# A change to a kernel

A Trainium2 kernel in Tile for eight cores. Each change is traced through the code before it is run; then its result is given, and at the end why.

## The inputs

From the reference program:

~~~python
kernel_name = 'mk_prb_d1_jaxref_r8_fab4a4'
_drawn_inputs = setup_float32
def setup_float32(seed: int=0):
    np.random.seed(seed)
    _w = jnp.asarray
    def _L0_attn_setup():
        import jax, jax.numpy as jnp
        import numpy as np
        EPS = 1e-08
        GROUPS = 128
        def log_g(x):
            return jnp.where(x >= 0, jnp.log(jax.nn.relu(x) + 0.5 + EPS), -jax.nn.softplus(-x) + EPS)
        def grouped_linear(x, W):
            B, S, D = x.shape
            G = W.shape[0]
            xg = x.reshape(B, S, G, D // G)
            y = jnp.einsum('bsgi,goi->bsgo', xg, W)
            return y.reshape(B, S, -1)
        def parallel_scan_log(log_coeffs, log_values):
            a_star = jnp.cumsum(log_coeffs + EPS, axis=1)
            log_h0_plus_b_star = jax.lax.cumlogsumexp(log_values - a_star, axis=1)
            return jnp.exp(a_star + log_h0_plus_b_star)
        key = jax.random.key(0)
        k_x, k_f, k_i, k_h = jax.random.split(key, 4)
        B, S, D, H = (4, 1024, 128, 128)
        din_g, dout_g = (D // GROUPS, H // GROUPS)
        fan_in = din_g
        bound = 1.0 / np.sqrt(fan_in)
        x_t = jax.random.normal(k_x, (B, S, D), dtype=jnp.float32)
        Wf = jax.random.uniform(k_f, (GROUPS, dout_g, din_g), jnp.float32, -bound, bound)
        Wi = jax.random.uniform(k_i, (GROUPS, dout_g, din_g), jnp.float32, -bound, bound)
        Wh = jax.random.uniform(k_h, (GROUPS, dout_g, din_g), jnp.float32, -bound, bound)
        return {'x_t': x_t, 'Wf': Wf, 'Wi': Wi, 'Wh': Wh}
    _L0_attn_in = _L0_attn_setup()
    def _L0_ffn_setup():
        import jax, jax.numpy as jnp
        import numpy as np
        TOP_K = 2
        key = jax.random.key(0)
        ks = jax.random.split(key, 5)
        B, T, D, F, E = (4, 256, 128, 512, 8)
        s = 0.02
        return {'x': jax.random.normal(ks[0], (B, T, D), jnp.float32), 'gate_w': jax.random.normal(ks[1], (D, E), jnp.float32) * s, 'w1': jax.random.normal(ks[2], (E, D, F), jnp.float32) * s, 'w3': jax.random.normal(ks[3], (E, D, F), jnp.float32) * s, 'w2': jax.random.normal(ks[4], (E, F, D), jnp.float32) * s}
    _L0_ffn_in = _L0_ffn_setup()
    _d = {'L0_attn_x_t': _L0_attn_in['x_t'], 'L0_attn_Wf': _L0_attn_in['Wf'], 'L0_attn_Wi': _L0_attn_in['Wi'], 'L0_attn_Wh': _L0_attn_in['Wh'], 'L0_ffn_gate_w': _L0_ffn_in['gate_w'], 'L0_ffn_w1': _L0_ffn_in['w1'], 'L0_ffn_w3': _L0_ffn_in['w3'], 'L0_ffn_w2': _L0_ffn_in['w2']}
    _x0 = _d['L0_attn_x_t']
    _d['L0_attn_x_t'] = jax.random.normal(jax.random.fold_in(jax.random.key(0), 1), (8, 256, 128), dtype=_x0.dtype)
    del _x0
    return _d
def setup_float32(seed=0):
    import zlib
    import numpy as np
    out = dict(_drawn_inputs(seed))
    spreads = {}
    factors = {'L0_ffn_gate_w': 8.0,
     'L0_ffn_w1': 8.0,
     'L0_ffn_w3': 8.0,
     'L0_ffn_w2': 8.0,
     'L0_attn_Wf': 6.197,
     'L0_attn_Wi': 5.353}
    for name, (base, spread) in spreads.items():
        noise = np.random.default_rng([zlib.crc32(name.encode()), seed]).standard_normal(out[name].shape)
        drawn = base * np.exp(spread * noise) if base else spread * noise
        out[name] = jnp.asarray(drawn.astype(out[name].dtype))
    for name, factor in factors.items():
        out[name] = (out[name] * factor).astype(out[name].dtype)
    return out
def setup_inputs():
    return {k: jnp.asarray(v).astype(jnp.bfloat16) for k, v in setup_float32(0).items()}
~~~

## The kernel

This version passes the check below.

~~~python
import concourse.bass as bass
import concourse.tile as tile
from concourse import mybir
from concourse import replica_groups as rg
from concourse.libnrt import PhysicalAddress
FP32 = mybir.dt.float32
BF16 = mybir.dt.bfloat16
ALU = mybir.AluOpType
ACTF = mybir.ActivationFunctionType
AX = mybir.AxisListType
ET = mybir.EngineType
B, S, D, E, F = 8, 256, 128, 8, 512
LN_EPS = 1e-5
EPS = 1e-8
C = 96
def input_shard_spec():
    return {"L0_attn_x_t": (("core_a", "core_b", "hbm"), None, None)}
def kernel(tc, ins, outs):
    nc = tc.nc
    with (
        tc.tile_pool(name="const", bufs=1) as cp,
        tc.tile_pool(name="work", bufs=1) as wp,
        tc.tile_pool(name="rot", bufs=4) as rp,
        tc.tile_pool(name="ps_m", bufs=1, space=bass.MemoryType.PSUM) as ps_m,
        tc.tile_pool(name="ps_1", bufs=2, space=bass.MemoryType.PSUM) as ps_1,
        tc.tile_pool(name="ps_3", bufs=2, space=bass.MemoryType.PSUM) as ps_3,
        tc.tile_pool(name="ps_y", bufs=2, space=bass.MemoryType.PSUM) as ps_y,
        tc.tile_pool(name="ps_o", bufs=1, space=bass.MemoryType.PSUM) as ps_o,
    ):
        body(tc, nc, ins, outs[0], cp, wp, rp, ps_m, ps_1, ps_3, ps_y, ps_o)
def body(tc, nc, ins, out, cp, wp, rp, ps_m, ps_1, ps_3, ps_y, ps_o):
    x = ins["L0_attn_x_t"]
    V, A, G, T = nc.vector, nc.scalar, nc.gpsimd, nc.tensor
    ordered = tc.manual_schedule(engines={ET.PE, ET.Activation, ET.DVE, ET.Pool, ET.SP})
    ordered.__enter__()
    x_sb = cp.tile([128, 2, D], BF16, name="x_sb")
    nc.sync.dma_start(out=x_sb[:], in_=x[0].rearrange("(p j) d -> p j d", j=2))
    g_sb = cp.tile([128, E], BF16, name="g_sb")
    A.dma_start(out=g_sb[:], in_=ins["L0_ffn_gate_w"][:, :])
    A.preload_act_table_set("natural_log_exp_and_others")
    wb = cp.tile([128, 2], BF16, name="wb")
    wa = cp.tile([128, 4], FP32, name="wa")
    wn = cp.tile([128, 1], FP32, name="wn")
    A.dma_start(out=wb[:, 0:1], in_=ins["L0_attn_Wf"].rearrange("g o i -> g (o i)"))
    nc.sync.dma_start(out=wb[:, 1:2], in_=ins["L0_attn_Wi"].rearrange("g o i -> g (o i)"))
    G.dma_start(out=wa[:, 2:3], in_=ins["L0_attn_Wh"].rearrange("g o i -> g (o i)"))
    w1 = cp.tile([128, E, F], BF16, name="w1")
    w3 = cp.tile([128, E, F], BF16, name="w3")
    w2 = cp.tile([128, E, 4, D], BF16, name="w2")
    for e0 in range(0, E, 2):
        sl = slice(e0, e0 + 2)
        nc.sync.dma_start(out=w1[:, sl, :], in_=ins["L0_ffn_w1"][sl].rearrange("e d f -> d e f"))
        nc.sync.dma_start(out=w3[:, sl, :], in_=ins["L0_ffn_w3"][sl].rearrange("e d f -> d e f"))
        nc.sync.dma_start(
            out=w2[:, sl, :, :], in_=ins["L0_ffn_w2"][sl].rearrange("e (p c) d -> p e c d", c=4)
        )
    warm = cp.tile([128, 512], BF16, name="warm")
    V.memset(warm[:], 0.0)
    ones = cp.tile([128, 128], BF16, name="ones")
    V.memset(ones[:], 1.0)
    eps_c = cp.tile([128, 1], FP32, name="eps_c")
    V.memset(eps_c[:], LN_EPS)
    rep = cp.tile([128, 2, 8], FP32, name="rep")
    V.memset(rep[:], 3.0e38)
    every = cp.tile([128, 8, S], BF16, name="every")
    V.memset(every[:], 0.0)
    ident = cp.tile([128, 128], BF16, name="ident")
    G.memset(ident[:], 0.0)
    G.affine_select(
        out=ident[:], in_=ident[:], compare_op=ALU.not_equal, fill=1.0,
        base=0, pattern=[[-1, 128]], channel_multiplier=1,
    )
    upper = cp.tile([128, 128], BF16, name="upper")
    G.affine_select(
        out=upper[:], in_=ones[:], compare_op=ALU.is_ge, fill=0.0,
        base=0, pattern=[[1, 128]], channel_multiplier=-1,
    )
    slot_i = cp.tile([128, C], mybir.dt.int32, name="slot_i")
    G.iota(slot_i[:], pattern=[[1, C]], base=1, channel_multiplier=0)
    slot = cp.tile([128, C], BF16, name="slot")
    G.tensor_copy(out=slot[:], in_=slot_i[:])
    cc_cm = tc.collective(
        replica_groups=[list(range(8))], shared_outs=[every[:]], sems=1
    )
    cc = cc_cm.__enter__()
    def warmup(k, w=512):
        wps = ps_1.tile([128, 512], FP32, name="wps", tag="h1")
        for _ in range(k):
            T.matmul(wps[:, :w], lhsT=warm[:, :128], rhs=warm[:, :w], start=True, stop=True)
    warmup(4)
    st = wp.tile([128, 2, 6], FP32, name="st")
    mv = wp.tile([128, 2, 2], FP32, name="mv")
    for j in range(2):
        V.bn_stats(out=st[:, j, :], in_=x_sb[:, j, :])
    for j in range(2):
        V.bn_aggr(out=mv[:, j, :], in_=st[:, j, :])
    xT_ps = ps_m.tile([128, 2, 128], BF16, name="xT_ps", tag="m")
    for j in range(2):
        T.transpose(xT_ps[:, j, :], x_sb[:, j, :], ident[:])
    lg_ps = ps_y.tile([128, 3, E], FP32, name="lg_ps", tag="y")
    T.matmul(lg_ps[:, 2, :], lhsT=ones[:], rhs=g_sb[:], start=True, stop=True)
    o_ps = ps_o.tile([128, 2, D], FP32, name="o_ps")
    T.matmul(o_ps[:], lhsT=ident[:], rhs=x_sb[:], start=True, stop=False, skip_group_check=True)
    warmup(1)
    warmup(1, 192)
    xT = wp.tile([128, 2, 128], BF16, name="xT")
    A.copy(out=xT[:], in_=xT_ps[:])
    gc = wp.tile([128, E], FP32, name="gc")
    V.scalar_tensor_tensor(
        out=gc[:], in0=lg_ps[:, 2, :], scalar=-1.0 / D, in1=g_sb[:], op0=ALU.mult, op1=ALU.add
    )
    rstd = wp.tile([128, 2], FP32, name="rstd")
    lnv = wp.tile([128, 2], FP32, name="lnv")
    A.activation(out=lnv[:], in_=mv[:, :, 1], func=ACTF.Ln, bias=eps_c[:])
    A.activation(out=rstd[:], in_=lnv[:], func=ACTF.Exp, scale=-0.5)
    G.tensor_copy(out=wa[:, 0:2], in_=wb[:])
    G.tensor_scalar(out=wn[:], in0=wa[:, 2:3], scalar1=-1.0, scalar2=None, op0=ALU.mult)
    G.tensor_scalar(out=wa[:, 3:4], in0=wa[:, 2:3], scalar1=0.5, scalar2=None, op0=ALU.mult)
    gh = wp.tile([128, E], BF16, name="gh")
    V.tensor_copy(out=gh[:], in_=gc[:])
    gl = wp.tile([128, E], BF16, name="gl")
    V.tensor_tensor(out=gl[:], in0=gc[:], in1=gh[:], op=ALU.subtract)
    for j in range(2):
        T.matmul(lg_ps[:, j, :], lhsT=xT[:, j, :], rhs=gh[:], start=True, stop=False)
        T.matmul(lg_ps[:, j, :], lhsT=xT[:, j, :], rhs=gl[:], start=False, stop=True)
    warmup(1, 320)
    xn = wp.tile([128, 2, D], BF16, name="xn")
    xnT_ps = ps_y.tile([128, 2, 128], BF16, name="xnT_ps", tag="y")
    for j in range(2):
        V.tensor_scalar(
            out=xn[:, j, :], in0=x_sb[:, j, :], scalar1=mv[:, j, 0:1],
            scalar2=rstd[:, j : j + 1], op0=ALU.subtract, op1=ALU.mult,
        )
        T.transpose(xnT_ps[:, j, :], xn[:, j, :], ident[:])
    warmup(4)
    z = lg_ps[:, 0:2, :]
    t8 = wp.tile([128, 2, 8], FP32, name="t8")
    for j in range(2):
        V.max(out=t8[:, j, :], in_=z[:, j, :])
    V.tensor_copy(out=rep[:, :, 0:2], in_=t8[:, :, 0:2])
    ar = wp.tile([128, 2, E], FP32, name="ar")
    V.tensor_tensor(
        out=ar[:], in0=z, in1=t8[:, :, 0:1].to_broadcast([128, 2, E]), op=ALU.subtract
    )
    xnT = wp.tile([128, 2, 128], BF16, name="xnT")
    V.tensor_copy(out=xnT[:], in_=xnT_ps[:])
    xa = xnT[:].rearrange("d j p -> d (j p)")
    V.tensor_tensor(
        out=ar[:], in0=ar[:], in1=rstd[:].unsqueeze(2).to_broadcast([128, 2, E]), op=ALU.mult
    )
    ex = wp.tile([128, 2, E], FP32, name="ex")
    A.activation(out=ex[:], in_=ar[:], func=ACTF.Exp)
    ab = wp.tile([128, 2, S], FP32, name="ab")
    pp = wp.tile([128, 2, S], BF16, name="pp")
    for k in range(2):
        V.tensor_scalar(
            out=pp[:, k, :], in0=xa, scalar1=wa[:, k : k + 1], scalar2=-40.0,
            op0=ALU.mult, op1=ALU.max,
        )
        A.activation(out=ab[:, k, :], in_=pp[:, k, :], func=ACTF.Exp, scale=-1.0)
    uu = wp.tile([128, 2, S], FP32, name="uu")
    for k in range(2):
        G.tensor_scalar(
            out=uu[:, k, :], in0=xa, scalar1=wa[:, k : k + 1], scalar2=-40.0,
            op0=ALU.mult, op1=ALU.min,
        )
    G.tensor_tensor(out=uu[:, 0, :], in0=uu[:, 0, :], in1=uu[:, 1, :], op=ALU.subtract)
    zr = wp.tile([128, 2, E], FP32, name="zr")
    for j in range(2):
        V.match_replace(
            out=zr[:, j, :], in_to_replace=rep[:, j, :], in_values=z[:, j, :], imm_value=3.0e38
        )
    A.activation(out=ab[:], in_=ab[:], func=ACTF.Ln, bias=1.0)
    A.preload_act_table_set("silu_and_others")
    pairs = lambda ap: ap.rearrange("p j (g k) -> p g j k", k=2)
    mk = wp.tile([128, 4, 2, 2], BF16, name="mk")
    V.tensor_tensor(out=mk[:], in0=pairs(zr[:]), in1=pairs(z), op=ALU.is_gt)
    pos_ps = ps_m.tile([128, 24], FP32, name="pos_ps", tag="m")
    pv = pos_ps[:, 0:16].rearrange("p (g j k) -> p g j k", g=4, j=2)
    nv = pos_ps[:, 16:24].rearrange("p (g k) -> p g k", g=4)
    T.matmul(pv[:, :, 0, :], lhsT=upper[:], rhs=mk[:, :, 0, :], start=True, stop=True)
    T.matmul(pv[:, :, 1, :], lhsT=upper[:], rhs=mk[:, :, 1, :], start=True, stop=False)
    T.matmul(pv[:, :, 1, :], lhsT=ones[:], rhs=mk[:, :, 0, :], start=False, stop=True)
    for j in range(2):
        T.matmul(nv, lhsT=ones[:], rhs=mk[:, :, j, :], start=j == 0, stop=j == 1)
    warmup(2)
    exm = wp.tile([128, 4, 2, 2], FP32, name="exm")
    den = wp.tile([128, 2], FP32, name="den")
    rden = wp.tile([128, 2], FP32, name="rden")
    V.tensor_tensor(out=exm[:], in0=pairs(ex[:]), in1=mk[:], op=ALU.mult)
    posm = wp.tile([128, 16, 2], BF16, name="posm")
    V.tensor_tensor(
        out=posm[:], in0=pos_ps[:, 0:16].unsqueeze(2).to_broadcast([128, 16, 2]),
        in1=mk[:].rearrange("p g j k -> p (g j k)").unsqueeze(2).to_broadcast([128, 16, 2]),
        op=ALU.mult,
    )
    P = wp.tile([128, 4, 2, 2, C], BF16, name="P")
    Pw = wp.tile([128, 4, 2, 2, C], BF16, name="Pw")
    wi = wp.tile([128, 16, 2], BF16, name="wi")
    slots = slot[:].rearrange("p (s d) -> p s d", d=2).unsqueeze(1).to_broadcast([128, 4, C // 2, 2])
    def per_slot(t, g):
        return t[:, g].rearrange("p j k (s d) -> p (j k) s d", d=2)
    def per_token(t, g):
        return t[:, 4 * g : 4 * g + 4, :].unsqueeze(2).to_broadcast([128, 4, C // 2, 2])
    def choose(g):
        V.tensor_tensor(out=per_slot(P, g), in0=slots, in1=per_token(posm, g), op=ALU.is_equal)
    def weigh(g, eng):
        eng.tensor_tensor(
            out=per_slot(Pw, g), in0=per_slot(P, g), in1=per_token(wi, g), op=ALU.mult
        )
    xg = wp.tile([128, E, C], BF16, name="xg")
    PT = wp.tile([128, E, 2, 128], BF16, name="PT")
    xg_pss, PT_pss = {}, {}
    def gather(g, pool, tag):
        xg_ps = xg_pss[g] = pool.tile([128, 2, C], FP32, name="xg_ps", tag=tag)
        for j in range(2):
            T.matmul(xg_ps[:], lhsT=xn[:, j, :], rhs=P[:, g, j], start=j == 0, stop=j == 1)
    def gather_out(g, eng, k0=0, k1=2):
        (eng.copy if eng is A else eng.tensor_copy)(
            out=xg[:, 2 * g + k0 : 2 * g + k1, :], in_=xg_pss[g][:, k0:k1, :]
        )
    def flip(g):
        PT_ps = PT_pss[g] = ps_m.tile([128, 2, 2, 128], BF16, name="PT_ps", tag="m")
        for k in range(2):
            for j in range(2):
                T.transpose(PT_ps[:C, k, j, :], Pw[:, g, j, k, :], ident[:])
    def flip_out(g, eng):
        (eng.copy if eng is A else eng.tensor_copy)(
            out=PT[:C, 2 * g : 2 * g + 2], in_=PT_pss[g][:C]
        )
    h1s, h3s, s1s, hhs = {}, {}, {}, {}
    ys = {}
    def mm1(e):
        h1 = h1s[e] = ps_1.tile([128, 4, C], FP32, name="h1", tag="h1")
        for c in range(4):
            T.matmul(h1[:, c, :], lhsT=w1[:, e, c::4], rhs=xg[:, e, :], start=True, stop=True)
    def mm3(e):
        h3 = h3s[e] = ps_3.tile([128, 4, C], FP32, name="h3", tag="h3")
        for c in range(4):
            T.matmul(h3[:, c, :], lhsT=w3[:, e, c::4], rhs=xg[:, e, :], start=True, stop=True)
    def silu(e):
        s1 = s1s[e] = rp.tile([128, 4, C], BF16, name="s1", tag="s1")
        A.activation(out=s1[:], in_=h1s[e][:], func=ACTF.Silu)
    def mult(e):
        hh = hhs[e] = rp.tile([128, 4, C], BF16, name="hh", tag="hh")
        V.tensor_tensor(out=hh[:], in0=s1s[e][:], in1=h3s[e][:], op=ALU.mult)
    def mm2(e):
        y_ps = ys[e] = ps_y.tile([128, D], FP32, name="y_ps", tag="y")
        for c in range(4):
            T.matmul(
                y_ps[:C], lhsT=hhs[e][:, c, :], rhs=w2[:, e, c, :],
                start=c == 0, stop=c == 3, skip_group_check=True,
            )
    y_sb = wp.tile([128, E, D], BF16, name="y_sb")
    def y_out(e):
        A.copy(out=y_sb[:C, e, :], in_=ys[e][:C])
    def scatter(e):
        for j in range(2):
            T.matmul(
                o_ps[:, j, :], lhsT=PT[:C, e, j, :], rhs=y_sb[:C, e, :], start=False,
                stop=False, skip_group_check=True,
            )
    cnt_i = wp.tile([128, 1], mybir.dt.int32, name="cnt_i")
    V.reduce_max(out=cnt_i[:], in_=nv, axis=AX.XY)
    choose(0)
    gather(0, ps_y, "y")
    V.reduce_sum(out=den[:], in_=exm[:].rearrange("p g j k -> p j g k"), axis=AX.XY)
    choose(1)
    gather(1, ps_y, "y")
    V.reciprocal(out=rden[:], in_=den[:])
    def weights(j):
        V.tensor_scalar(
            out=wi[:].rearrange("p (g j k) d -> p g j k d", g=4, j=2)[:, :, j],
            in0=exm[:, :, j, :].unsqueeze(3).to_broadcast([128, 4, 2, 2]),
            scalar1=rden[:, j : j + 1], scalar2=None, op0=ALU.mult,
        )
    gather_out(0, V, 0, 1)
    gather_out(0, V, 1, 2)
    choose(2)
    gather_out(1, V)
    weights(0)
    weights(1)
    th = wp.tile([128, 2, S], FP32, name="th")
    tt = wp.tile([128, 2, S], FP32, name="tt")
    hm = wp.tile([128, S], FP32, name="hm")
    t1 = wp.tile([128, S], FP32, name="t1")
    fs = wp.tile([128, 128, 2], FP32, name="fs")
    vs = wp.tile([128, 128, 2], FP32, name="vs")
    hs = wp.tile([128, S], BF16, name="hs")
    e1 = 1.0 + EPS
    jp = lambda ap: ap.rearrange("d (j p) -> d p j", j=2)
    def attention(step):
        if step == 8:
            G.tensor_tensor(out=tt[:, 0, :], in0=ab[:, 0, :], in1=ab[:, 1, :], op=ALU.subtract)
        if step == 1:
            G.tensor_tensor(out=tt[:, 0, :], in0=tt[:, 0, :], in1=uu[:, 0, :], op=ALU.subtract)
        if step == 0:
            A.activation(out=tt[:, 1, :], in_=xa, func=ACTF.Relu, scale=wn[:])
        if step == 2:
            A.activation(out=hm[:], in_=xa, func=ACTF.Relu, scale=wa[:, 3:4])
        if step == 3:
            A.activation(out=th[:, 0, :], in_=tt[:, 0, :], func=ACTF.Tanh, scale=0.5)
            G.tensor_scalar(out=t1[:], in0=th[:, 0, :], scalar1=1.0, scalar2=None, op0=ALU.add)
            G.tensor_scalar(
                out=fs[:], in0=jp(th[:, 0, :]), scalar1=-0.5 * e1, scalar2=0.5 * e1,
                op0=ALU.mult, op1=ALU.add,
            )
        if step == 9:
            A.activation(out=th[:, 1, :], in_=tt[:, 1, :], func=ACTF.Tanh, scale=-0.5)
        if step == 4:
            V.scalar_tensor_tensor(
                out=hm[:], in0=th[:, 1, :], scalar=0.25, in1=hm[:], op0=ALU.mult, op1=ALU.add
            )
        if step == 5:
            V.scalar_tensor_tensor(
                out=vs[:], in0=jp(hm[:]), scalar=0.25 * (1.0 + 2 * EPS), in1=jp(t1[:]),
                op0=ALU.add, op1=ALU.mult,
            )
        if step == 6:
            V.tensor_tensor_scan(
                out=hs[:], data0=fs[:].rearrange("d p j -> d (p j)"),
                data1=vs[:].rearrange("d p j -> d (p j)"), initial=0.0,
                op0=ALU.mult, op1=ALU.add,
            )
        if step == 7:
            for j in range(2):
                T.matmul(
                    o_ps[:, j, :], lhsT=hs[:, j::2], rhs=ident[:], start=False, stop=False,
                    skip_group_check=True,
                )
    def overflow():
        with tc.If(n_max > C):
            posq = wp.tile([128, 2, E], FP32, name="posq")
            wiq = wp.tile([128, 2, E], FP32, name="wiq")
            p1 = wp.tile([128, 2, 2, C], BF16, name="p1")
            un = lambda t: t[:, :, 0].rearrange("p (g j k) -> p g j k", g=4, j=2)
            G.tensor_copy(out=pairs(posq[:]), in_=un(posm))
            G.tensor_copy(out=pairs(wiq[:]), in_=un(wi))
            with tc.For_i(1, -(-S // C)) as _:
                G.tensor_scalar(out=posq[:], in0=posq[:], scalar1=-float(C), scalar2=None, op0=ALU.add)
                with tc.For_i(0, E) as e:
                    ee = bass.ds(e, 1)
                    for j in range(2):
                        G.tensor_scalar(
                            out=p1[:, 0, j, :], in0=slot[:], scalar1=posq[:, j, ee], scalar2=None,
                            op0=ALU.is_equal,
                        )
                        G.tensor_scalar(
                            out=p1[:, 1, j, :], in0=p1[:, 0, j, :], scalar1=wiq[:, j, ee],
                            scalar2=None, op0=ALU.mult,
                        )
                    q_ps = ps_y.tile([128, C], FP32, name="q_ps", tag="y")
                    for j in range(2):
                        T.matmul(
                            q_ps[:], lhsT=xn[:, j, :], rhs=p1[:, 0, j, :], start=j == 0, stop=j == 1
                        )
                    xq = rp.tile([128, C], BF16, name="xq", tag="xq")
                    A.copy(out=xq[:], in_=q_ps[:])
                    q1 = ps_y.tile([128, 4, C], FP32, name="q1", tag="y")
                    q3 = ps_y.tile([128, 4, C], FP32, name="q3", tag="y")
                    for w, q in ((w1, q1), (w3, q3)):
                        for c in range(4):
                            T.matmul(
                                q[:, c, :], lhsT=w[:, ee, c::4].rearrange("d o f -> d (o f)"),
                                rhs=xq[:], start=True, stop=True,
                            )
                    sq = rp.tile([128, 4, C], FP32, name="sq", tag="sq")
                    A.activation(out=sq[:], in_=q1[:], func=ACTF.Silu)
                    vq = rp.tile([128, 4, C], FP32, name="vq", tag="vq")
                    A.copy(out=vq[:], in_=q3[:])
                    hq = rp.tile([128, 4, C], BF16, name="hq", tag="hq")
                    G.tensor_tensor(out=hq[:], in0=sq[:], in1=vq[:], op=ALU.mult)
                    qy = ps_y.tile([128, D], FP32, name="qy", tag="y")
                    for c in range(4):
                        T.matmul(
                            qy[:C], lhsT=hq[:, c, :],
                            rhs=w2[:, ee, c, :].rearrange("p o d -> p (o d)"),
                            start=c == 0, stop=c == 3, skip_group_check=True,
                        )
                    yq = rp.tile([128, D], BF16, name="yq", tag="y")
                    A.copy(out=yq[:C], in_=qy[:C])
                    t_ps = ps_y.tile([128, 2, 128], BF16, name="t_ps", tag="y")
                    for j in range(2):
                        T.transpose(t_ps[:C, j, :], p1[:, 1, j, :], ident[:])
                    tq = rp.tile([128, 2, 128], BF16, name="tq", tag="tq")
                    A.copy(out=tq[:C], in_=t_ps[:C])
                    for j in range(2):
                        T.matmul(
                            o_ps[:, j, :], lhsT=tq[:C, j, :], rhs=yq[:C], start=False,
                            stop=False, skip_group_check=True,
                        )
    n_max = nc.values_load(cnt_i[0:1, 0:1])
    attention(8)
    mm1(0)
    mm3(0)
    mm1(1)
    mm3(1)
    gather(2, ps_m, "m")
    overflow()
    silu(0)
    silu(1)
    weigh(0, G)
    attention(1)
    gather_out(2, A)
    mm1(2)
    silu(2)
    mult(0)
    mm1(3)
    silu(3)
    mm3(2)
    mm2(0)
    y_out(0)
    attention(0)
    attention(2)
    mult(1)
    weigh(1, G)
    flip(0)
    mult(2)
    choose(3)
    weigh(2, G)
    weigh(3, G)
    mm3(3)
    mm2(1)
    flip_out(0, V)
    mult(3)
    mm1(4)
    silu(4)
    y_out(1)
    mm3(4)
    mm2(2)
    gather(3, ps_m, "m")
    gather_out(3, A)
    mult(4)
    mm1(5)
    silu(5)
    y_out(2)
    attention(3)
    mm3(5)
    flip(1)
    flip_out(1, V)
    mm2(3)
    mult(5)
    mm1(6)
    silu(6)
    attention(9)
    y_out(3)
    flip(2)
    flip_out(2, V)
    scatter(0)
    mm3(6)
    mult(6)
    attention(4)
    mm2(4)
    mm1(7)
    silu(7)
    y_out(4)
    scatter(1)
    flip(3)
    flip_out(3, A)
    mm3(7)
    mm2(5)
    y_out(5)
    mult(7)
    attention(5)
    attention(6)
    scatter(2)
    scatter(3)
    mm2(6)
    y_out(6)
    mm2(7)
    y_out(7)
    scatter(4)
    scatter(5)
    scatter(6)
    attention(7)
    scatter(7)
    ordered.__exit__(None, None, None)
    fin = wp.tile([128, 2, D], BF16, name="fin")
    A.copy(out=fin[:], in_=o_ps[:])
    nc.sync.dma_start(out=out[0].rearrange("(p j) d -> p j d", j=2), in_=fin[:])
    fin2 = fin[:].rearrange("p j d -> p (j d)")
    for arm in tc.SwitchCoreId([ET.Pool], n=128):
        r = arm.logical % 8
        base = arm.logical - r
        here = arm.pa.phys
        dst = rg.logical_to_physical_core_id(base, arm.node_id_4)
        if r != 0:
            pa = PhysicalAddress.from_phys(dst)
            cc.remote_dma(
                every[:, r, :], fin2, remote_sem=cc.sems[0], pid=pa.pnc,
                routing_id=pa.rid, dma_engine_mask=rg.get_dma_mask_from_physical(here, dst),
            )
        else:
            cc.wait_entry_barrier(synchronizes=[])
            total = sum(
                bin(rg.get_dma_mask_from_physical(
                    rg.logical_to_physical_core_id(base + q, arm.node_id_4), here)).count("1")
                for q in range(1, 8)
            )
            cc.wait_inc(cc.sems[0], total, acquire=[every[:]])
    cc_cm.__exit__(None, None, None)
    nc.sync.dma_start(
        out=out[1:8].rearrange("r (p j) d -> p r (j d)", j=2), in_=every[:, 1:8, :]
    )
~~~

## The check

Each version is built for the chip and then run in the instruction-level simulator with its race detector on. The run must end, and the outputs must be finite and agree with the reference within bounds. A version can fail by a data race, a semaphore race, a deadlock, NaN or inf, wrong values, a read of memory that it has not written, or a refusal by the build. The simulator fills memory that was never written with NaN and refuses most reads of bytes that still belong to an earlier tile. Tile gives a tile its slot at its first write; tiles of one tag take their slots in the order in which the code first writes them, while other ready work may be reordered; a deadlock over slots is found when the kernel is built.

## Change 1, to the kernel above

~~~diff
--- before.py
+++ after.py
@@ -231,7 +231,8 @@
     h1s, h3s, s1s, hhs = {}, {}, {}, {}
     ys = {}
     def mm1(e):
-        h1 = h1s[e] = ps_1.tile([128, 4, C], FP32, name="h1", tag="h1")
+        pool, tag = (ps_m, "m") if e == 2 else (ps_1, "h1")
+        h1 = h1s[e] = pool.tile([128, 4, C], FP32, name="h1", tag=tag)
         for c in range(4):
             T.matmul(h1[:, c, :], lhsT=w1[:, e, c::4], rhs=xg[:, e, :], start=True, stop=True)
     def mm3(e):
@@ -395,81 +396,81 @@
     mm3(0)
     mm1(1)
     mm3(1)
-    gather(2, ps_m, "m")
+    gather(2, ps_y, "y")
+    mm1(2)
     overflow()
     silu(0)
     silu(1)
     weigh(0, G)
     attention(1)
+    silu(2)
     gather_out(2, A)
-    mm1(2)
-    silu(2)
     mult(0)
     mm1(3)
     silu(3)
     mm3(2)
     mm2(0)
     y_out(0)
-    attention(0)
-    attention(2)
     mult(1)
     weigh(1, G)
-    flip(0)
+    mm3(3)
+    attention(0)
     mult(2)
     choose(3)
     weigh(2, G)
     weigh(3, G)
-    mm3(3)
-    mm2(1)
-    flip_out(0, V)
-    mult(3)
     mm1(4)
     silu(4)
+    flip(0)
+    mm2(1)
     y_out(1)
+    mult(3)
+    flip_out(0, V)
     mm3(4)
-    mm2(2)
+    attention(2)
+    mm1(5)
     gather(3, ps_m, "m")
     gather_out(3, A)
+    silu(5)
     mult(4)
-    mm1(5)
-    silu(5)
+    mm2(2)
     y_out(2)
     attention(3)
     mm3(5)
-    flip(1)
-    flip_out(1, V)
-    mm2(3)
     mult(5)
     mm1(6)
     silu(6)
+    flip(1)
+    flip_out(1, V)
+    scatter(0)
+    mm2(3)
+    y_out(3)
     attention(9)
-    y_out(3)
+    mm3(6)
+    mult(6)
+    mm1(7)
+    silu(7)
+    attention(4)
     flip(2)
     flip_out(2, V)
-    scatter(0)
-    mm3(6)
-    mult(6)
-    attention(4)
+    scatter(1)
     mm2(4)
-    mm1(7)
-    silu(7)
     y_out(4)
-    scatter(1)
+    mm3(7)
+    mult(7)
+    scatter(2)
     flip(3)
     flip_out(3, A)
-    mm3(7)
     mm2(5)
     y_out(5)
-    mult(7)
     attention(5)
     attention(6)
-    scatter(2)
     scatter(3)
     mm2(6)
     y_out(6)
+    scatter(4)
     mm2(7)
     y_out(7)
-    scatter(4)
     scatter(5)
     scatter(6)
     attention(7)
~~~

### Trace

1. The hunks, in order:
   - `mm1`: for e == 2 the `h1` tile ([128, 4, 96] FP32, 1536 bytes) comes from `ps_m`, tag "m" (bufs=1), instead of `ps_1`, tag "h1" (bufs=2).
   - Schedule: `gather(2)` moves from `ps_m` "m" to `ps_y` "y" (bufs=2). `mm1(2)` moves ahead of `overflow()`, and `silu(2)` ahead of `gather_out(2, A)`.
   - The rest permutes `mm1/mm3/mm2`, `silu`, `flip`, `scatter`, `y_out`, `mult`, `attention`. It touches tags m, h1, h3, y, s1, hh and the buffers xg, PT, y_sb, tt, hm.

2. PSUM space: `ps_m` 1, `ps_1` 2, `ps_3` 2, `ps_y` 2, `ps_o` 1, which makes 8 banks. The 1536-byte tile fits the 2 KiB bank, and the gather tile needs 768 bytes. No pool grows.

3. Does early `mm1(2)` read an unwritten xg? It reads `xg[:, 2, :]`. `gather_out(g)` writes `xg[:, 2*g + k0 : 2*g + k1, :]`, so expert 2 belongs to g=1, and `gather_out(1, V)` stands above. `mm1(4)` needs g=2, and `gather_out(2, A)` precedes it. `mm1(6)` needs g=3, and `gather_out(3, A)` precedes it. Every reader follows its writer.

4. Tag "m", one slot: xT_ps, pos_ps, h1(2), PT(0), xg(3), PT(1), PT(2), PT(3). pos_ps is last read by the posm multiply and by `V.reduce_max(out=cnt_i[:], in_=nv...`, both before `mm1(2)`. h1(2) is freed by `silu(2)`, which precedes `flip(0)`. PT(0) is freed by `flip_out(0, V)` ahead of `gather(3)`, and xg(3) by `gather_out(3, A)` ahead of `flip(1)`. Each later flip follows the previous flip_out.

5. Tag "y" across the If: can `overflow()` starve? `gather(2)` takes the slot that gather(0) freed and stays live, because `gather_out(2, A)` comes after the block. One slot is left inside. q_ps is freed by the xq copy. q1 is written, then q3's first matmul waits for q1. q1's only reader is `A.activation(out=sq[:], in_=q1[:]...`, which needs nothing of q3 and precedes the vq copy on ScalarE. Then qy, freed by yq, and t_ps, freed by tq, go singly. The path serialises without a cycle. Afterwards y_ps(0) takes that slot, y_ps(1) waits on `gather_out(2, A)`, y_ps(2) on `y_out(0)`, and y_ps(7) on `y_out(5)`, all earlier in the text.

6. Tag "h1": experts 0, 1, 3, 4, 5, 6, 7. `mm1(3)` waits on `silu(0)`, `mm1(4)` on `silu(1)`, `mm1(5)` on `silu(3)`, `mm1(6)` on `silu(4)`, `mm1(7)` on `silu(5)`. Tag "h3": `mm3(2)` waits on `mult(0)`, `mm3(3)` on `mult(1)`, `mm3(4)` on `mult(2)`, `mm3(7)` on `mult(5)`. All these releases are printed earlier.

7. SBUF rotation, four slots: `silu(4)` waits on `mult(0)`, and `silu(7)` on `mult(3)`. `mult(4)` waits on `mm2(0)`, `mult(5)` on `mm2(1)`, `mult(6)` on `mm2(2)`, `mult(7)` on `mm2(3)`. Each `mm2` precedes its `mult` in the new text. Since every data and slot dependency points backward in the one text order, the engine queues close no cycle.

8. Middle stretch for data: `flip(0)` reads Pw from `weigh(0, G)`. `weigh(3, G)` follows `choose(3)`, and `gather(3)` follows it too. `scatter(0)` follows `flip_out(0, V)` and `y_out(0)`. `scatter(2)` needs PT group 1 and `y_out(2)`, `scatter(4)` needs `flip_out(2, V)` and `y_out(4)`, and `scatter(6)` needs `flip_out(3, A)` and `y_out(6)`. All stand above their readers.

9. Attention order is now 8, 1, 0, 2, 3, 9, 4, 5, 6, 7. Step 9 reads tt[:, 1] from 0. Step 4 reads hm from 2 and th[:, 1] from 9. Step 5 reads t1 from 3, step 6 reads fs and vs, step 7 reads hs.

10. Could an early start flag damage a sum? The Trainium skill's PSUM page says a first matmul clears the written-bits of its whole bank in the quadrants written. h1(2) has `start=True, stop=True` for each c and no open sum in its bank. `o_ps` is alone in `ps_o`, and its scatters only add, in the same order among themselves as before.

11. Weighing: no fault was found. The riskiest access is `gather(2, ps_y, "y")` held across `overflow()`, which leaves one slot. It is closed by `A.activation(out=sq[:], in_=q1[:], func=ACTF.Silu)`, which frees q1 without q3. The forecast is a pass.

Verdict before the run: it passes the check (chance of passing: 88 in 100).

### Result

The version deadlocked.

~~~text
concourse.bass_interp.DeadlockException: Deadlock detected!
Tile q_ps_369 (needed by I-334, BassTileConditionalBlock from kernel.py::333) is waiting for a slot of tag 'y' of pool 'ps_y' (bufs=2); only 1 of that tag's slots is held (by xg_ps_326), but this control-flow block can't start until as many are free as its body uses.
If the tiles on a line above must be live at the same time, raise bufs= for their tag or give some of them another tag.
Core 0, ins I-405, InstActivation from kernel.py::244 deadlocked waiting for instruction I-334, BassTileConditionalBlock from kernel.py::333 to start in instruction I-405
Core 0, ins I-407, InstActivation from kernel.py::244 deadlocked waiting for instruction I-405, InstActivation from kernel.py::244 to start in instruction I-407
Core 0, ins I-408, InstTensorTensor from kernel.py::208 deadlocked waiting for instruction I-334, BassTileConditionalBlock from kernel.py::333 to start in instruction I-408
Core 0, ins I-409, InstTensorTensor from kernel.py::297 deadlocked waiting for instruction I-408, InstTensorTensor from kernel.py::208 to start in instruction I-409
Core 0, ins I-411, InstActivation from kernel.py::244 deadlocked waiting for instruction I-407, InstActivation from kernel.py::244 to start in instruction I-411
Core 0, ins I-412, InstTensorCopy from kernel.py::219 deadlocked waiting for instruction I-411, InstActivation from kernel.py::244 to start in instruction I-412
Core 0, ins I-414, InstTensorTensor from kernel.py::247 deadlocked waiting for instruction I-405, InstActivation from kernel.py::244 to complete in instruction I-414
Core 0, ins I-414, InstTensorTensor from kernel.py::247 deadlocked waiting for instruction I-334, BassTileConditionalBlock from kernel.py::333 to start in instruction I-414
Core 0, ins I-416, InstMatmult from kernel.py::237 deadlocked waiting for instruction I-334, BassTileConditionalBlock from kernel.py::333 to start in instruction I-416
Core 0, ins I-417, InstMatmult from kernel.py::237 
~~~

## Trying a fix

Block I-334, the `tc.If` of `overflow()`, cannot start: `q_ps_369` stands for tag 'y', whose two slots the body uses, while `xg_ps_326` holds one. That tile comes from `gather(2, ps_y, "y")`, which the change moved from tag "m". Its release is the line-219 copy I-412, `gather_out(2, A)`, printed after the block. In ScalarE order I-412 waits for I-411, I-407 and I-405, the calls `silu(2)`, `silu(1)` and `silu(0)`, and I-405 waits for I-334, closing the circle. Step 5 wrongly let the block run with one slot. The message is cut at I-417. Both 'y' slots must be releasable before the block, so the copy belongs above `overflow()`; returning the gather to "m" would undo the change. No other 'y' tile is held across the block.

~~~diff
--- before.py
+++ after.py
@@ -399,4 +399,5 @@
     gather(2, ps_y, "y")
     mm1(2)
+    gather_out(2, A)
     overflow()
     silu(0)
@@ -405,5 +406,4 @@
     attention(1)
     silu(2)
-    gather_out(2, A)
     mult(0)
     mm1(3)
~~~

The copy of `xg_ps` then depends only on `gather(2)`, and the gathers 0 and 1 are already copied out, so both 'y' slots come free before the block. No tile or byte is added. `xg` for experts 4 and 5 is merely written earlier. `h1` of expert 2 still crosses the block, but in tag "m", which the body never uses. The later m, h1, h3, y, s1 and hh releases all precede their next writers, so a hidden second deadlock is a small risk. Chance of passing: 93 in 100.

The patched version passed the check.

The run confirms that with the copy above `overflow()` the block starts, and that no second deadlock was hidden; the patched version was not run on a chip. The patch cures the fault. It gives up the change's order of `silu(2)` ahead of `gather_out(2, A)`: all three `silu` calls now queue behind the copy on ScalarE. A VectorE copy above the block would release the slot too. Returning the gather to "m" by itself would be no cure: `h1` of expert 2 needs that tag's one slot, which `gather_out(2, A)` would release, and in the change that copy stands on ScalarE behind `silu(2)`, which reads `h1`. The order would have to change as well.

## Why change 1 failed

A Tile `If` "can't start until as many are free as its body uses": the message gives that rule. The body writes `q_ps`, `q1`, `q3`, `qy` and `t_ps` in tag "y", and it uses both slots of that tag. Before the change, `gather(2, ps_m, "m")` kept that tag clear, and gathers 0 and 1 were already copied out above the block.

On a chip. The build stops while the instructions are being ordered, so no program exists and nothing reaches a chip.

The trace in hindsight. Step 5 went wrong. It asked the right question, saw that `gather(2)` "stays live" across `overflow()`, then answered "The path serialises without a cycle". That treated the If body as ordinary instructions taking slots one at a time. The slots must be free before the block starts, so q3 waiting for q1 inside the body never comes into play.

The printed warning was in the layout: q1 and q3 share tag "y" with two slots, and the replaced line used `ps_m`. Step 7's "every data and slot dependency points backward in the one text order" is false for the same reason: the block's slot need pointed forward to a copy printed below it. Step 11 named the right access but rested on step 5's argument, so its "no fault was found" and its forecast of a pass are false too. The patched version makes that one dependency point backward.

To carry over. When a tile that the block's body does not use is written before a Tile `If` and released only after it under a manual schedule, whether its place or its tag was changed, and the body's own tiles of that tag are all first written inside the block, check that the tile's tag still has free as many slots as the block's body uses, since the block cannot start with fewer.
